# A change to a kernel

A Trainium2 kernel in raw Bass. Each change is traced through the code before it is run; then its result is given, and at the end why.

## The inputs

From the reference program:

~~~python
kernel_name = 'mk_recurrent_d2_jaxref_r8_7eb036'
~~~

The reference program's inputs, by name, type and shape:

~~~text
L0_attn_x: float32 [32, 256, 128]
L0_attn_Wq: float32 [128, 128]
L0_attn_Wk: float32 [128, 128]
L0_attn_Wv: float32 [128, 128]
L0_attn_Wo: float32 [128, 128]
L0_ffn_centroids: float32 [8, 128]
L0_ffn_ln_g: float32 [8, 128]
L0_ffn_ln_b: float32 [8, 128]
L0_ffn_W1: float32 [8, 128, 512]
L0_ffn_b1: float32 [8, 512]
L0_ffn_W2: float32 [8, 512, 128]
L0_ffn_b2: float32 [8, 128]
L1_attn_w_r: float32 [128, 128]
L1_attn_w_k: float32 [128, 128]
L1_attn_w_v: float32 [128, 128]
L1_attn_w_g: float32 [128, 128]
L1_attn_w_o: float32 [128, 128]
L1_attn_time_maa_k: float32 [128]
L1_attn_time_maa_v: float32 [128]
L1_attn_time_maa_r: float32 [128]
L1_attn_time_maa_g: float32 [128]
L1_attn_time_decay: float32 [16]
L1_attn_time_faaaa: float32 [16]
L1_attn_ln_g: float32 [128]
L1_attn_ln_b: float32 [128]
L1_ffn_gate_w: float32 [128, 8]
L1_ffn_gate_b: float32 [8]
L1_ffn_w1: float32 [8, 128, 512]
L1_ffn_b1: float32 [8, 512]
L1_ffn_w2: float32 [8, 512, 128]
L1_ffn_b2: float32 [8, 128]
~~~

## The kernel

This version passes the check below. Parts that the changes do not touch are left out, as marked.

~~~python
from collections import namedtuple
from contextlib import ExitStack
import concourse.bass as bass
from concourse import mybir
ALU = mybir.AluOpType
ACT = mybir.ActivationFunctionType
F32 = mybir.dt.float32
I32 = mybir.dt.int32
U32 = mybir.dt.uint32
AX = mybir.AxisListType
P = 128
B, L, D = 32, 256, 128
TOK = B * L
NT = TOK // P
GT = 4
G = NT // GT
GW = GT * P
E, F = 8, 512
FC = F // P
HEADS, HN = 16, 8
SLOT = 256
HALVES = SLOT // P
CHOICES = (1, 2)
TILES = tuple(TOK * c // SLOT + E - 1 for c in CHOICES)
# ... lines 25 to 38 left out
ENGINES = 5
# ... lines 40 to 44 left out
CREDIT = 2
# ... lines 46 to 58 left out
C_MAA = C_CENT + E
C_GNG = C_MAA + 4
C_GNB = C_GNG + 1
# ... lines 62 to 72 left out
def program(nc, a, out):
    with ExitStack() as ctx:
# ... lines 75 to 81 left out
        S = sb("S", [P, NT, D])
# ... lines 83 to 85 left out
        COLS = sb("COLS", [P, P])
        IDENT = sb("IDENT", [P, P])
# ... lines 88 to 91 left out
        EPSC = sb("EPSC", [P, 3])
# ... lines 93 to 102 left out
        WA = sb("WA", [P, 4, D])
        WT = sb("WT", [P, 5, D])
# ... lines 105 to 108 left out
        TE = sb("TE", [P, MAXT], I32)
# ... lines 110 to 114 left out
        WTS = sb("WTS", [P, 3, NT])
# ... lines 116 to 132 left out
        PS = ctx.enter_context(nc.psum_tensor("PS", [P, 8, 512], F32))
# ... lines 134 to 138 left out
        phase_done = sem("phase_done")
# ... lines 140 to 154 left out
        tiles_made = sem("tiles_made")
# ... lines 156 to 183 left out
        RW = some("a1", "xs_in0 xs_in1 turned xt_made mix_steps mixed kv_proj r_proj g_made k_kept v_kept r_kept "
                        "g_kept kv_made kv_added chunk_steps prod_made red_made gn_steps sq_made "
                        "sd_in sd_made yn_made yt_made ya_made yg_made s_made s_kept pad_zeroed")
        def rounds(eng, first, count, body, ways=2, turns=1):
# ... lines 188 to 191 left out
        def tile_rounds(eng, first, end, body):
            start = first
            while start < WB or (end - start) % WB:
                body(start, start % WB, start // WB)
                start += 1
            rounds(eng, start, end - start, body, WB)
        def hold(eng, s, value):
            eng.wait_ge(s, value)
            eng.sem_inc(passed, 1)
        def arrive(sp):
            sp.sem_inc(phase_done, 1)
        def barrier(eng, n):
            eng.drain().then_inc(phase_done, 1)
            eng.wait_ge(phase_done, ENGINES * n)
        def row(arr, g, j):
            return arr[:, bass.ds(g * GT + j, 1), :].rearrange("p a d -> p (a d)")
        def grp(arr, g):
            return arr[:, bass.ds(g * GT, GT), :]
# ... lines 210 to 228 left out
        N_SM = t3(12, NT)
        MEAN, VAR, SD, RS, NB = 0, 5, 7, 9, 11
# ... lines 231 to 247 left out
        F_D = [t4(HALVES, ROW) for _ in range(WB)]
# ... lines 249 to 252 left out
        F_PAR = [t4(FC + 2) for _ in range(2)]
# ... lines 254 to 260 left out
        M_SM = [t7(9, PT) for _ in range(4)]
# ... lines 262 to 271 left out
        R_G = [t6(GW) for _ in range(2)]
        R_P = [t6(1024), B2[:].rearrange("p e d -> p (e d)")]
        R_Y = [t6(GW) for _ in range(2)]
        R_SQ = t6(GW)
        R_YN = t6(GT, D)
        R_XX = R_YN.rearrange("p a b -> p (a b)")
        R_YG = WA[:].rearrange("p a d -> p (a d)")
        R_SM = t6(4, 64)
# ... lines 280 to 295 left out
        def sp_recurrence(sp):
            def load(i, par, use):
                hold(sp, RW.turned, i + 1)
                sp.dma_start(R_XS[par], grp(XN, i)).then_inc((RW.xs_in0, RW.xs_in1)[par], 16)
# ... lines 300 to 306 left out
        def sp_experts(sp, la):
            f = FF[la]
            def load(t, q, use):
# ... lines 310 to 316 left out
                sp.wait_ge(f.h_made, t + CREDIT - WB + 1)
                load_hidden(sp, la, e, q)
                sp.wait_ge(f.y_made, t + CREDIT - WB + 1)
# ... lines 320 to 330 left out
        def all_stored(sp, la):
            f = FF[la]
            sp.wait_ge(f.y_out0, 16 * HALVES * ((TILES[la] + 1) // 2))
            sp.wait_ge(f.y_out1, 16 * HALVES * (TILES[la] // 2))
        def sp_fetch_y(sp):
            def fetch(g):
                q = g % YB
                if g >= YB:
                    sp.wait_ge(CB[1].u_made, g - YB + CREDIT + 1)
# ... lines 340 to 386 left out
        def pe_norm(pe):
            s = LNS
            def turn(i):
                pe.wait_ge(s.xn_made, i + 1)
                if i >= 2:
                    pe.wait_ge(s.xt_made, i - 1)
                for j in range(PT):
                    last = pe.transpose(PS[:, 2 * (i % 2) + j // GT, j % GT * P:(j % GT + 1) * P],
                                        XN[:, i * PT + j, :], IDENT[:])
                last.then_inc(s.xn_turned, 1)
# ... lines 397 to 415 left out
        def pe_linear_attention(pe):
            def turn(g):
                pe.wait_ge(N0.xn_made, g + 1)
                if g >= LEAD:
                    pe.wait_ge(N0.lg_kept, g)
                for j in range(GT):
                    last = pe.transpose(PS[:, TURN_BANKS[g], j * P:(j + 1) * P], XN[:, g * GT + j, :], IDENT[:])
                last.then_inc(AT.turned, 1)
# ... lines 424 to 473 left out
            def turn_back(g):
                pe.wait_ge(AT.out_made, g + 1)
                pe.wait_ge(AT.s_kept, g)
                for j in range(GT):
                    last = pe.transpose(PS[:, 7, j * P:(j + 1) * P], A_O[:, j, :], IDENT[:])
                last.then_inc(AT.o_turned, 1)
            def final(g):
                pe.wait_ge(AT.ot_kept, g + 1)
                for j in range(GT):
                    last = pe.matmul(PS[:, 7, j * D:(j + 1) * D], A_OT[:, j * P:(j + 1) * P], WA[:, 3, :],
                                     start=True, stop=True)
                last.then_inc(AT.s_made, 1)
            def body(g):
# ... lines 487 to 492 left out
                if g > 0:
                    turn_back(g - 1)
                if g + LEAD < G:
                    turn(g + LEAD)
# ... lines 497 to 499 left out
                if g > 0:
                    final(g - 1)
                if g + LEAD < G:
                    logits(g + LEAD)
            turn(0)
            pe.wait_ge(cols_kept, 1)
            logits(0)
            turn(1)
            turn(2)
# ... lines 509 to 511 left out
            logits(2)
            turn(3)
            logits(3)
            for g in range(G):
# ... lines 516 to 522 stand in the diff
            pe.sem_inc(f.y_made, CREDIT)
            loads = LOADS_BEFORE[la]
            def turn(t, q, use):
                par = q % 2
                if la == 0:
                    pe.wait_ge(E0.scaled, t + 1)
                else:
                    pe.wait_ge(rows_in[q], 16 * (loads[q] + use + 1))
                pe.wait_ge(f.xf_made, t + 1)
                rows = F_D[q][:, :, 0:D] if la else F_Z[par]
                for h in range(HALVES):
                    last = pe.transpose(PS[:, par, h * P:(h + 1) * P], rows[:, h, :], IDENT[:])
                last.then_inc(f.turned, 1)
            def hidden(t, q, use):
                par = q % 2
                pe.wait_ge(w_in[q], 32 * (loads[q] + use + 1))
                pe.wait_ge(f.xf_made, t + CREDIT + 1)
                pe.wait_ge(f.hid_made, t + 1)
                for c in range(FC):
                    last = pe.matmul(PS[:, 2 + 2 * par + c // 2, (c % 2) * SLOT:(c % 2 + 1) * SLOT],
                                     F_W1[q][:, c * P:(c + 1) * P], F_X[par], start=True, stop=True)
                last.then_inc(f.h_made, 1)
            def result(t, q, use):
# ... lines 546 to 551 stand in the diff
                                         F_W2[q][:, c, :], start=(c == 0), stop=(c == FC - 1))
                last.then_inc(f.y_made, 1)
            def body(t, q, use):
# ... lines 555 to 564 stand in the diff
        def pe_recurrence(pe):
            xs_in = (RW.xs_in0, RW.xs_in1)
            pe.sem_inc(RW.turned, CREDIT)
            def turn(g, par, use):
                pe.wait_ge(xs_in[par], 16 * (use + 1))
                pe.wait_ge(RW.xt_made, g)
                if not (isinstance(g, int) and g < 2):
                    pe.wait_ge(RW.g_kept, g - 1)
                for j in range(GT):
                    last = pe.transpose(PS[:, 0, j * P:(j + 1) * P], R_XS[par][:, j, :], IDENT[:])
                last.then_inc(RW.turned, 1)
            def project_kvr(g, first=False):
# ... lines 577 to 579 left out
                if not first:
                    pe.wait_ge(RW.yg_made, g - 2)
                    pe.wait_ge(RW.yn_made, g - 2)
                    pe.wait_ge(RW.s_kept, g - 3 + CREDIT)
                for i in range(3):
                    for j in range(GT):
                        last = pe.matmul(PS[:, 1 + i, j * D:(j + 1) * D], R_MIX[:, i, j * P:(j + 1) * P],
                                         WT[:, i, :], start=True, stop=True)
# ... lines 588 to 590 left out
            def project_g(g):
                pe.wait_ge(RW.xt_made, g + 2 if not isinstance(g, int) or g + 2 <= G else G)
                pe.matmul(PS[:, 0, :], WT[:, 3, :], R_MIX[:, 3, :], start=True, stop=True).then_inc(RW.g_made, 1)
            def chunk(g, par, c):
# ... lines 595 to 599 left out
                for h in range(4):
                    kv = KV[par].rearrange("p (h t q) -> p h t q", t=GT, q=64)[:, 4 * c + h, :, :]
                    ps = PS[:, 4 + 2 * (c % 2) + h // 2, (h % 2) * 256:(h % 2 + 1) * 256]
                    pv = ps.rearrange("p (t q) -> p t q", q=64)
                    pe.matmul(pv, TOEP[:, 4 * c + h, 0:P], kv, start=True, stop=False)
# ... lines 605 to 610 stand in the diff
                pe.wait_ge(RW.k_kept, g + 3 if not isinstance(g, int) or g + 3 <= G else G)
                pe.wait_ge(RW.kv_added, g + 3 if not isinstance(g, int) or g + 3 <= G else G)
                for j in range(GT):
                    last = pe.transpose(PS[:, 1, j * P:(j + 1) * P], R_YN[:, j, :], IDENT[:])
                last.then_inc(RW.yt_made, 1)
            def final(g):
                pe.wait_ge(RW.yg_made, g + 1)
                pe.wait_ge(RW.v_kept, g + 4 if not isinstance(g, int) or g + 4 <= G else G)
                for j in range(GT):
                    last = pe.matmul(PS[:, 2, j * D:(j + 1) * D], R_YG[:, j * P:(j + 1) * P], WT[:, 4, :],
                                     start=True, stop=True)
                last.then_inc(RW.s_made, 1)
            def body(g, par, use, has=(1, 1, 1, 1)):
# ... lines 624 to 630 left out
                if has[0]:
                    final(g - 2)
                if has[3]:
                    turn(g + 2, par, use + 1)
# ... lines 635 to 637 left out
                if has[1]:
                    turn_back(g - 1)
            turn(0, 0, 0)
            turn(1, 1, 0)
            pe_ranks(pe)
            project_kvr(0, True)
# ... lines 644 to 651 stand in the diff
            rounds(eng, 2, G - 4, body, turns=2)
            body(G - 2, (G - 2) % 2, (G - 2) // 2, (1, 1, 1, 0))
            body(G - 1, (G - 1) % 2, (G - 1) // 2, (1, 1, 0, 0))
        def act_merge(act):
            s = LNS
            def root(i):
                act.wait_ge(s.var_made, i + 1)
                nc.scalar.activation(M_SM[i % 4][:, 6, :], M_SM[i % 4][:, 5, :], ACT.Sqrt).then_inc(s.sd_made, 1)
            def apply(i):
                act.wait_ge(s.rs_made, i + 1)
                for j in range(PT):
                    last = nc.scalar.activation(XN[:, i * PT + j, :], X[:, i * PT + j, :], ACT.Identity,
                                                scale=M_SM[i % 4][:, 7, j:j + 1], bias=M_SM[i % 4][:, 8, j:j + 1])
                last.then_inc(s.xn_made, 1)
            def keep(i):
# ... lines 667 to 669 left out
                nc.scalar.activation(M_T[i % 2].rearrange("p (b a) c -> p b (a c)", b=2),
                                     PS[:, 2 * (i % 2):2 * (i % 2) + 2, :], ACT.Copy).then_inc(s.xt_made, 1)
# ... lines 672 to 680 left out
        def act_linear_attention(act):
            def root(b):
                tiles = slice(BATCHES[b][0] * GT, BATCHES[b][1] * GT)
                act.wait_ge(N0.var_made, b + 1)
                nc.scalar.activation(N_SM[:, SD:SD + 2, tiles], N_SM[:, VAR:VAR + 2, tiles], ACT.Sqrt
                                     ).then_inc(N0.sd_made, 1)
            def normalize(g):
                act.wait_ge(N0.rs_made, batch_of(g) + 1)
                for j in range(g * GT, (g + 1) * GT):
                    last = nc.scalar.activation(XN[:, j, :], X[:, j, :], ACT.Identity, scale=N_SM[:, RS, j:j + 1],
                                                bias=N_SM[:, NB, j:j + 1])
                last.then_inc(N0.xn_made, 1)
# ... lines 693 to 708 left out
            def exps(g, par):
# ... lines 710 to 712 left out
                nc.scalar.activation(A_VA[par][:, :, 0:D], kv[:, :, 1, :], ACT.Copy).then_inc(AT.v_made, 1)
                nc.scalar.activation(A_E2.rearrange("p a b -> p (a b)"), PS[:, 1, :], ACT.Exp
                                     ).then_inc(AT.eq_made, 1)
            def keep_out(g):
                act.wait_ge(AT.o_turned, g + 1)
                nc.scalar.activation(A_OT, PS[:, 7, :], ACT.Copy).then_inc(AT.ot_kept, 1)
            def keep_s(g):
                act.wait_ge(AT.s_made, g + 1)
                nc.scalar.activation(S[:, g * GT:(g + 1) * GT, :], PS[:, 7, :].rearrange("p (a d) -> p a d", d=D), ACT.Copy
                                     ).then_inc(AT.s_kept, 1)
            def decays(heads):
                act.wait_ge(lw_made, 2)
                act.wait_ge(expo_made, 1)
                for h in heads:
                    nc.scalar.activation(TOEP[:, h, :], EXPO, ACT.Exp, scale=LW[:, h:h + 1]).then_inc(exp_made, 1)
            def body(g):
# ... lines 729 to 736 left out
                if g + LEAD + 1 < G:
                    normalize(g + LEAD + 1)
# ... lines 739 to 747 left out
            nc.scalar.activation(COLS[:], PS[:, 7, 0:P], ACT.Copy).then_inc(cols_kept, 1)
            normalize(0)
            root(1)
            keep_turned(0)
            normalize(1)
            normalize(2)
# ... lines 754 to 758 left out
            normalize(3)
# ... lines 760 to 762 left out
            normalize(4)
            keep_logits(3)
            for g in range(G):
# ... lines 766 to 772 stand in the diff
                act.wait_ge(rows_in[q], 16 * (use + 1))
                act.wait_ge(f.turned, t + 1)
                for h in range(HALVES):
                    last = nc.scalar.activation(F_Z[q % 2][:, h, :], F_D[q][:, h, 0:D], ACT.Identity,
                                                scale=F_D[q][:, h, D + 1:D + 2])
                last.then_inc(E0.scaled, 1)
            def hidden(t, q):
                par = q % 2
                act.wait_ge(f.h_made, t + CREDIT + 1)
                act.wait_ge(f.par_made, t + 1)
                act.wait_ge(f.y_made, t + 1)
                for c in range(FC):
                    last = nc.scalar.activation(
                        F_H[par][:, c, :], PS[:, 2 + 2 * par + c // 2, (c % 2) * SLOT:(c % 2 + 1) * SLOT],
                        func, bias=F_PAR[par][:, c:c + 1])
                last.then_inc(f.hid_made, 1)
            def silu(t, q):
                act.wait_ge(E0.summed, t + CREDIT + 1)
                nc.scalar.activation(F_Y[q % 2], F_Y[q % 2], ACT.Silu).then_inc(f.y_kept, 1)
            def both(t, q, use):
                scale(t + 2, (q + 2) % WB, use + (q + 2) // WB)
# ... lines 794 to 800 stand in the diff
                scale(t, t, 0)
            hidden(0, 0)
            tile_rounds(act, 1, n - 2, both)
            for t in (n - 2, n - 1):
                hidden(t, t % WB)
                silu(t - 1, (t - 1) % WB)
            silu(n - 1, (n - 1) % WB)
        def act_combine(act):
            b = CB[1]
            def first_choice(g, q, use):
                act.wait_ge(got[q], GOT_BEFORE + 16 * CHOICES[1] * (use + 1))
                act.wait_ge(b.u_made, g + CREDIT - 1)
                for j in range(GT):
                    last = nc.scalar.activation(PS[:, q % 2, j * D:(j + 1) * D], C_Y[q][:, j, :], ACT.Identity,
                                                scale=WTS[:, 0, bass.ds(g * GT + j, 1)])
                last.then_inc(w0_made, 1)
            def silu(g, par):
                act.wait_ge(b.u_made, g + CREDIT + 1)
                act.wait_ge(b.post_steps, g + CREDIT - 1)
                nc.scalar.activation(PS[:, C_SILU + par, :], PS[:, C_TOTAL + par, :], ACT.Silu).then_inc(b.silu_made, 1)
            def body(g, q, use):
                first_choice(g, q, use)
# ... lines 823 to 825 left out
            act.wait_ge(b.u_made, CREDIT)
# ... lines 827 to 832 left out
        def act_recurrence(act):
            def keep_turned(g, par):
                act.wait_ge(RW.turned, g + CREDIT + 1)
                nc.scalar.activation(R_XT[par][:, :, 1:L + 1], PS[:, 0, :].rearrange("p (s t) -> p s t", s=2),
                                     ACT.Copy).then_inc(RW.xt_made, 1)
            def keep_kvr(g, par):
# ... lines 839 to 841 left out
                for ps, dst, s in ((1, R_K, RW.k_kept), (2, R_V, RW.v_kept), (3, R_R[par], RW.r_kept)):
                    if ps == 3:
                        act.wait_ge(RW.r_proj, g + 1)
                    nc.scalar.activation(dst.rearrange("p (h t n) -> p t h n", t=GT, n=HN),
                                         PS[:, ps, :].rearrange("p (t h n) -> p t h n", t=GT, n=HN),
                                         ACT.Copy).then_inc(s, 1)
            def gates(g, par, first=False):
                act.wait_ge(RW.g_made, g + 1)
                if not first:
                    act.wait_ge(RW.yg_made, g - 1)
                nc.scalar.activation(R_G[par], PS[:, 0, :], ACT.Silu).then_inc(RW.g_kept, 1)
            def squares(g, par):
                act.wait_ge(RW.red_made, 4 * g + 4)
                nc.scalar.activation(R_SQ, R_Y[par], ACT.Square).then_inc(RW.sq_made, 1)
            def roots(g):
                act.wait_ge(RW.sd_in, g + 1)
                nc.scalar.activation(R_SM[:, 2, :], R_SM[:, 1, :], ACT.Sqrt, scale=1.0 / HN,
                                     bias=EPSC[:, 2:3]).then_inc(RW.sd_made, 1)
            def affine(g):
# ... lines 861 to 866 stand in the diff
                                     ).then_inc(RW.s_kept, 1)
            def body(g, par, use, has=(1, 1, 1, 1)):
                if has[1]:
# ... lines 870 to 874 left out
                if has[0]:
                    keep_s(g - 2)
                if has[3]:
                    keep_turned(g + 2, par)
                if has[1]:
                    affine(g - 1)
                if has[2]:
                    gates(g + 1, 1 - par, not has[1])
            act.sem_inc(RW.s_kept, CREDIT)
            keep_turned(0, 0)
            keep_turned(1, 1)
            keep_kvr(0, 0)
            gates(0, 0, True)
            all_groups(act, body)
# ... lines 889 to 896 stand in the diff
                v.tensor_tensor(sm[:, 0, :], st[:, :, 1], st[:, :, 4], ALU.add).then_inc(s.ln_steps, k.one())
                v.tensor_tensor(sm[:, 1, :], st[:, :, 1], st[:, :, 4], ALU.subtract)
                v.tensor_tensor(sm[:, 2, :], st[:, :, 2], st[:, :, 5], ALU.add).then_inc(s.ln_steps, k.one())
            def squares():
                v.wait_ge(s.ln_steps, k.all())
                v.scalar_tensor_tensor(out=sm[:, 3, :], in0=sm[:, 1, :], scalar=D / 4.0, in1=sm[:, 1, :],
                                       op0=ALU.mult, op1=ALU.mult).then_inc(s.ln_steps, k.one())
                v.tensor_scalar(sm[:, 0, :], sm[:, 0, :], 0.5, None, ALU.mult).then_inc(s.ln_steps, k.one())
# ... lines 905 to 907 left out
            def variance():
                v.wait_ge(s.ln_steps, k.all())
                v.tensor_scalar(sm[:, 5, :], sm[:, 4, :], 1.0 / D, LN_EPS, ALU.mult, ALU.add
                                ).then_inc(s.var_made, 1)
            return sums, squares, both, variance
        def dve_norm(v):
# ... lines 914 to 920 left out
            def variances(b):
# ... lines 922 to 932 left out
                v.tensor_scalar(sm[MEAN], sm[0], 0.5, None, ALU.mult).then_inc(s.ln_steps, k.one())
# ... lines 934 to 937 left out
                v.tensor_scalar(sm[VAR], sm[4], 1.0 / D, LN_EPS, ALU.mult, ALU.add).then_inc(s.rt_steps, kr.one())
# ... lines 939 to 941 left out
            def scales(b):
                tiles = slice(BATCHES[b][0] * GT, BATCHES[b][1] * GT)
                sm = [N_SM[:, i, tiles] for i in range(12)]
                v.wait_ge(s.sd_made, b + 1)
                v.reciprocal(N_SM[:, RS:RS + 2, tiles], N_SM[:, SD:SD + 2, tiles]).then_inc(s.rt_steps, kr.one())
# ... lines 947 to 977 left out
            def slots(p):
# ... lines 979 to 987 left out
                v.tensor_tensor(D_EQ[:, tiles, :], ranks, D_OH[:, p, PT:2 * PT, :], ALU.mult).then_inc(s.ranks_read, 1)
# ... lines 989 to 1011 left out
        def dve_merge(v, choose):
            b, s = CB[0], LNS
            k = Steps(s.ln_steps, 6)
            def gate(i):
                v.wait_ge(got[i % YB], 16 * (i // YB + 1))
                v.tensor_tensor(M_Y[i], M_Y[i], pair(S, i), ALU.mult).then_inc(b.post_steps, 1)
# ... lines 1018 to 1028 left out
            def inverses(i):
                v.wait_ge(s.sd_made, i + 1)
                v.reciprocal(M_SM[i % 4][:, 7, :], M_SM[i % 4][:, 6, :]).then_inc(b.u_steps, 1)
            def shifts(i):
                sm = M_SM[i % 4]
                v.wait_ge(b.u_steps, i + 1)
                v.scalar_tensor_tensor(out=sm[:, 8, :], in0=sm[:, 0, :], scalar=-1.0, in1=sm[:, 7, :],
                                       op0=ALU.mult, op1=ALU.mult).then_inc(s.rs_made, 1)
            def logits(i):
                v.wait_ge(s.logits_made, i + 1)
                v.tensor_tensor(pair(LG, i), PS[:, 4 + i % 2, 0:PT * E].rearrange("p (t e) -> p t e", e=E),
                                GB[:].unsqueeze(1).to_broadcast([P, PT, E]), ALU.add).then_inc(s.lg_kept, 1)
# ... lines 1041 to 1057 left out
        def dve_route(v):
# ... lines 1059 to 1078 left out
            def chosen():
# ... lines 1080 to 1113 left out
            def tiles():
# ... lines 1115 to 1118 left out
                v.tensor_copy(TE[:], TEF[:]).then_inc(tiles_made, 1)
            names = "choose chosen weights running_totals begins slots tiles"
            return namedtuple("Route", names)(choose, chosen, weights, running_totals, begins, slots, tiles)
        def dve_linear_attention(v):
# ... lines 1123 to 1143 left out
            def divide(g):
# ... lines 1145 to 1148 left out
                v.reciprocal(A_DD, A_DD).then_inc(AT.out_steps, ko.one())
# ... lines 1150 to 1154 left out
            def body(g):
# ... lines 1156 to 1183 left out
                if 8 <= g < 12:
                    for h in range(4 * (g - 8), 4 * (g - 7)):
                        v.wait_ge(toep_cut, h + 1)
                        v.scalar_tensor_tensor(out=TOEP[:, h, 0:P], in0=IDENT[:], scalar=TU[:, h:h + 1],
                                               in1=TOEP[:, h, 0:P], op0=ALU.mult, op1=ALU.add)
# ... lines 1189 to 1205 left out
            for g in range(G):
                body(g)
            wv = WT[:, 1, :].rearrange("p (h m) -> p h m", m=HN)
            v.wait_ge(N0.lg_kept, WEIGHT_AT + 2)
            v.tensor_reduce(WVM[:], wv, AX.X, ALU.add).then_inc(wv_meaned, 1)
# ... lines 1211 to 1217 stand in the diff
            v.sem_inc(f.y_kept, CREDIT)
            if la == 0:
                v.sem_inc(E0.summed, CREDIT)
            def destinations(t, q, use):
                kd.at(t)
                v.wait_ge(rows_in[q], 16 * (LOADS_BEFORE[la][q] + use + 1))
                if not (isinstance(t, int) and t < WB):
                    v.wait_ge((f.y_out0, f.y_out1)[q % 2], 16 * HALVES * (2 * use + q // 2 - 1))
# ... lines 1226 to 1230 left out
                v.tensor_tensor(c, first, TEF[:, bass.ds(t, 1)].to_broadcast([P, HALVES]), ALU.not_equal
                                ).then_inc(f.dst_steps, kd.one())
                v.wait_ge(f.dst_steps, kd.all())
                v.scalar_tensor_tensor(out=c, in0=c, scalar=float(TOK), in1=number, op0=ALU.mult, op1=ALU.add
# ... lines 1235 to 1237 left out
            def inputs(t, q, use):
                par = q % 2
                e = v.value_load(TE[0:1, bass.ds(t, 1)], min_val=0, max_val=E - 1)
                hold(v, f.hid_made, t + 1)
                if la == 0:
                    v.tensor_copy(F_PAR[par][:, FC:FC + 1], COLS[:, bass.ds(e + C_LNG, 1)])
                    v.tensor_copy(F_PAR[par][:, FC + 1:FC + 2], COLS[:, bass.ds(e + C_LNB, 1)])
                v.tensor_copy(F_PAR[par][:, 0:FC], COLS[:, bass.ds(e * FC + C_B1[la], FC)]
                              ).then_inc(f.par_made, 1)
                destinations(t, q, use)
                v.wait_ge(f.turned, t + CREDIT + 1)
                v.wait_ge(f.h_made, t + 1)
                v.wait_ge(f.par_made, t + 1)
                ps = PS[:, par, 0:SLOT]
                if la == 0:
                    v.tensor_scalar(F_X[par], ps, F_PAR[par][:, FC:FC + 1], F_PAR[par][:, FC + 1:FC + 2],
                                    ALU.mult, ALU.add).then_inc(f.xf_made, 1)
                else:
                    v.tensor_copy(F_X[par], ps).then_inc(f.xf_made, 1)
                return e
            def out_bias(e, t, q):
                par = q % 2
                if isinstance(t, int) and t == 0:
                    v.wait_ge(b2_in, 16 * (la + 1))
                b2 = B2[:, bass.ds(e, 1), :]
                if la == 0:
                    hold(v, E0.summed, t + 1)
                    v.tensor_tensor(F_U[par], F_D[q][:, :, 0:D], b2.to_broadcast([P, HALVES, D]), ALU.add
                                    ).then_inc(f.b2_made, 1)
                    return
                hold(v, f.y_kept, t + 1)
                v.tensor_copy(F_B2[par], b2.rearrange("p e d -> p (e d)")).then_inc(f.b2_made, 1)
            def result(t, q, use):
                par = q % 2
                v.wait_ge(f.y_made, t + CREDIT + 1)
                v.wait_ge(f.b2_made, t + 1)
                v.wait_ge(f.dst_steps, kd.per * (t + 1))
                if not (isinstance(t, int) and t < 2):
                    v.wait_ge((f.y_out0, f.y_out1)[par], 16 * HALVES * (2 * use + q // 2))
                ps = PS[:, 6 + par, 0:SLOT].rearrange("p (h d) -> p h d", d=D)
                if la == 0:
                    v.tensor_tensor(F_Y[par], ps, F_U[par], ALU.add).then_inc(E0.summed, 1)
                    return
                v.tensor_tensor(F_Y[par], ps, F_B2[par].unsqueeze(1).to_broadcast([P, HALVES, D]), ALU.add
                                ).then_inc(f.y_kept, 1)
            def body(t, q, use):
# ... lines 1284 to 1290 stand in the diff
            for t in (n - 2, n - 1):
                result(t, t % WB, t // WB)
        def dve_combine(v):
            b = CB[1]
            v.sem_inc(b.u_made, CREDIT)
            v.sem_inc(b.post_steps, CREDIT)
            def total(g, q):
                par = q % 2
                v.wait_ge(w0_made, g + 1)
                v.wait_ge(b.silu_made, g - 1 if not isinstance(g, int) else max(g - 1, 0))
                for j in range(GT):
                    y = slice(j * D, (j + 1) * D)
                    last = v.scalar_tensor_tensor(out=PS[:, C_TOTAL + par, y], in0=C_Y[q][:, GT + j, :],
                                                  scalar=WTS[:, 1, bass.ds(g * GT + j, 1)], in1=PS[:, par, y],
                                                  op0=ALU.mult, op1=ALU.add)
                last.then_inc(b.u_made, 1)
            def gated(g, par):
                v.wait_ge(b.silu_made, g + 1)
                if not (isinstance(g, int) and g < 2):
                    v.wait_ge(b.x_made, g - 1)
                v.tensor_tensor(C_G[par], PS[:, C_SILU + par, :].rearrange("p (a d) -> p a d", d=D), grp(S, g), ALU.mult
                                ).then_inc(b.post_steps, 1)
            def body(g, q, use):
# ... lines 1314 to 1321 left out
        def pool_combine(pool):
            b = CB[1]
            for g in range(G):
                tiles = slice(g * GT, (g + 1) * GT)
                pool.wait_ge(b.post_steps, g + CREDIT + 1)
                pool.tensor_tensor(X[:, tiles, :], C_G[g % 2], X[:, tiles, :], ALU.add).then_inc(b.x_made, 1)
        def dve_recurrence(v, route):
# ... lines 1329 to 1333 left out
            v.sem_inc(RW.prod_made, CREDIT)
# ... lines 1335 to 1348 left out
            def products(g, par, c):
# ... lines 1350 to 1352 left out
                if not (isinstance(g, int) and 4 * g + c < 2):
                    v.wait_ge(RW.red_made, 4 * g + c - 1)
# ... lines 1355 to 1359 left out
            def total(g, par, c):
                v.wait_ge(RW.prod_made, 4 * g + c + 1 + CREDIT)
                v.tensor_reduce(R_Y[par][:, c * P:(c + 1) * P].rearrange("p (a m) -> p a m", m=HN),
                                R_P[c % 2].rearrange("p (a m n) -> p a m n", n=HN, m=HN), AX.X, ALU.add
                                ).then_inc(RW.red_made, 1)
            def sum_squares(g):
                v.wait_ge(RW.sq_made, g + 1)
                v.tensor_reduce(R_SM[:, 1, :], R_SQ.rearrange("p (a m) -> p a m", m=HN), AX.X, ALU.add
                                ).then_inc(RW.sd_in, 1)
            def last_products(g, par):
                v.wait_ge(RW.k_kept, g + 1)
                v.wait_ge(RW.v_kept, g + 1)
                if not (isinstance(g, int) and g < 2):
                    v.wait_ge(RW.chunk_steps, 4 * g - 4)
                for h in range(12, HEADS):
                    kv = KV[par].rearrange("p (h t m n) -> p h t m n", t=GT, m=HN, n=HN)[:, h, :, :, :]
                    k = PS[:, 1, :].rearrange("p (t h n) -> p t h n", t=GT, n=HN)[:, :, h, :]
                    vals = R_V.rearrange("p (h t m) -> p h t m", t=GT, m=HN)[:, h, :, :]
                    last = v.tensor_tensor(kv, k.unsqueeze(2).to_broadcast([P, GT, HN, HN]),
                                           vals.unsqueeze(3).to_broadcast([P, GT, HN, HN]), ALU.mult)
                last.then_inc(RW.kv_added, 1)
            def inverses(g):
                kc.at(g)
                v.wait_ge(RW.sd_made, g + 1)
                v.wait_ge(RW.r_kept, g + 3 if not isinstance(g, int) or g + 3 <= G else G)
                v.reciprocal(PS[:, 3, 0:64], R_SM[:, 2, :]).then_inc(RW.gn_steps, kc.one())
            def normalize(g, par):
                v.wait_ge(RW.gn_steps, kc.all())
                v.tensor_tensor(R_YN.rearrange("p t (h m) -> p h t m", m=HN),
# ... lines 1389 to 1394 stand in the diff
                v.wait_ge(RW.s_made, g)
                v.tensor_tensor(R_YG, PS[:, 1, :], R_G[par], ALU.mult).then_inc(RW.yg_made, 1)
            def body(g, par, use, has=(1, 1, 1, 1)):
# ... lines 1398 to 1409 left out
                if before:
                    inverses(g - 1)
                total(g, par, 2)
                if before:
                    normalize(g - 1, other)
                products(g, par, 3)
                total(g, par, 3)
                if before:
                    gate(g - 1, other)
# ... lines 1419 to 1421 left out
            route.chosen()
# ... lines 1423 to 1426 left out
            route.begins()
            last_products(0, 0)
            route.slots()
# ... lines 1430 to 1438 stand in the diff
            row = lambda n: a[n].rearrange("(o d) -> o d", o=1)
            sp.dma_start(TD[:], row("L1_attn_time_decay").to_broadcast([P, HEADS])).then_inc(td_in, 16)
            def load_x(g):
# ... lines 1442 to 1451 left out
            for c, n in ((C_MAA, "time_maa_k"), (C_MAA + 1, "time_maa_v"), (C_MAA + 2, "time_maa_r"),
                         (C_MAA + 3, "time_maa_g"), (C_GNG, "ln_g"), (C_GNB, "ln_b")):
# ... lines 1454 to 1461 left out
            sp.dma_start(GB[:], row("L1_ffn_gate_b").to_broadcast([P, E])).then_inc(params_in, 16)
            sp.dma_start(TU[:], row("L1_attn_time_faaaa").to_broadcast([P, HEADS])).then_inc(params_in, 16)
# ... lines 1464 to 1481 left out
            arrive(sp)
# ... lines 1483 to 1487 left out
            sp.wait_ge(phase_done, ENGINES)
# ... lines 1489 to 1493 left out
            all_stored(sp, 0)
            sp_fetch_pairs(sp)
            barrier(sp, 2)
# ... lines 1497 to 1503 stand in the diff
                sp.wait_ge(s, G // 2 * 16 * GT * CHOICES[1])
            for t in range(WB):
# ... lines 1506 to 1512 stand in the diff
            sp_fetch_y(sp)
        @block.gpsimd
        def _(pool):
# ... lines 1516 to 1521 left out
            made(pool.affine_select(out=IDENT[:], in_=ONES[:], compare_op=ALU.is_equal, fill=0.0, base=0,
# ... lines 1523 to 1525 left out
            bv = BLOCK[:, 0:D].rearrange("p (h n) -> p h n", n=HN)
            ov = ONES[:].rearrange("p (h n) -> p h n", n=HN)
            made(pool.affine_select(out=bv, in_=ov, compare_op=ALU.is_ge, fill=0.0, base=0,
                                    pattern=[[-HN, HEADS], [0, HN]], channel_multiplier=1))
            made(pool.affine_select(out=bv, in_=bv, compare_op=ALU.is_ge, fill=0.0, base=HN - 1,
                                    pattern=[[HN, HEADS], [0, HN]], channel_multiplier=-1))
            made(pool.affine_select(out=BLOCK[:, D:D + HEADS], in_=ONES[:, 0:HEADS], compare_op=ALU.is_ge, fill=0.0,
                                    base=0, pattern=[[-HN, HEADS]], channel_multiplier=1))
            made(pool.affine_select(out=BLOCK[:, D:D + HEADS], in_=BLOCK[:, D:D + HEADS], compare_op=ALU.is_ge,
                                    fill=0.0, base=HN - 1, pattern=[[HN, HEADS]], channel_multiplier=-1))
# ... lines 1536 to 1555 left out
            barrier(pool, 1)
            pool_store_y(pool, 0)
            barrier(pool, 2)
            def kv_products(g, par):
# ... lines 1560 to 1562 left out
                for c in range(3):
                    of_heads = slice(c * HEADS, (c + 1) * HEADS)
                    k = R_K.rearrange("p (a n) -> p a n", n=HN)[:, of_heads, :]
                    vals = R_V.rearrange("p (a m) -> p a m", m=HN)[:, of_heads, :]
                    pool.tensor_tensor(
                        KV[par].rearrange("p (a m n) -> p a m n", n=HN, m=HN)[:, of_heads, :, :],
                        k.unsqueeze(2).to_broadcast([P, HEADS, HN, HN]),
                        vals.unsqueeze(3).to_broadcast([P, HEADS, HN, HN]), ALU.mult).then_inc(RW.kv_made, 1)
# ... lines 1571 to 1579 left out
            for g in range(G):
                if g + 1 < G:
                    kv_products(g + 1, (g + 1) % 2)
                if g == 0:
                    pool.wait_ge(slots_made, 1)
# ... lines 1585 to 1591 stand in the diff
        def _(pe):
            pe.wait_ge(consts_made, 1)
            pe.wait_ge(cols_in, COL_PARAMS)
            pe.transpose(PS[:, 7, 0:P], ROWS, IDENT[:]).then_inc(cols_turned, 1)
            pe_linear_attention(pe)
            barrier(pe, 1)
            pe_experts(pe, 0)
# ... lines 1599 to 1606 stand in the diff
            nc.scalar.activation(LW[:], TD[:], ACT.Exp).then_inc(lw_made, 1)
            act_linear_attention(act)
            barrier(act, 1)
            act_experts(act, 0, ACT.Relu)
# ... lines 1611 to 1618 stand in the diff
            v.memset(ROWS, 0.0).then_inc(rows_zeroed, 1)
            v.memset(EMPTY, 0.0).then_inc(rows_zeroed, 1)
            v.memset(D_OH, 0.0)
            v.memset(D_RUN[:, 0, :], 0.0)
            for par in range(2):
                v.memset(A_VA[par][:, :, D:D + HEADS], 1.0)
            v.wait_ge(lw_made, 1)
            v.tensor_scalar(LW[:], LW[:], 1.0e4, -1.0, ALU.min, ALU.mult).then_inc(lw_made, 1)
            dve_linear_attention(v)
            barrier(v, 1)
            dve_experts(v, 0)
            route = dve_route(v)
# ... lines 1631 to 1638 stand in the diff
        'L0_ffn_ln_b', 'L0_ffn_W1', 'L0_ffn_b1', 'L0_ffn_W2', 'L0_ffn_b2', 'L1_attn_w_r', 'L1_attn_w_k',
        'L1_attn_w_v', 'L1_attn_w_g', 'L1_attn_w_o', 'L1_attn_time_maa_k', 'L1_attn_time_maa_v',
        'L1_attn_time_maa_r', 'L1_attn_time_maa_g', 'L1_attn_time_decay', 'L1_attn_time_faaaa', 'L1_attn_ln_g',
        'L1_attn_ln_b', 'L1_ffn_gate_w', 'L1_ffn_gate_b', 'L1_ffn_w1', 'L1_ffn_b1', 'L1_ffn_w2', 'L1_ffn_b2']
def kernel(**inputs):
# ... lines 1644 to 1649 left out
    for name in _INS:
        arr = _np.ascontiguousarray(inputs[name])
# ... lines 1652 to 1657 left out
~~~

## The check

Each version is built for the chip and then run in the instruction-level simulator with its race detector on. The run must end, and the outputs must be finite and agree with the reference within bounds. A version can fail by a data race, a semaphore race, a deadlock, NaN or inf, wrong values, a read of memory that it has not written, or a refusal by the build. The simulator fills memory that was never written with NaN and refuses most reads of bytes that still belong to an earlier tile.

## Change 1, to the kernel above

~~~diff
--- before.py
+++ after.py
@@ -516,7 +516,7 @@
                 body(g)
             turn_back(G - 1)
             final(G - 1)
-        def pe_experts(pe, la):
+        def pe_experts(pe, la, last_turn=None, last_final=None):
             f, n = FF[la], TILES[la]
             pe.sem_inc(f.turned, CREDIT)
             pe.sem_inc(f.h_made, CREDIT)
@@ -546,6 +546,8 @@
                 par = q % 2
                 pe.wait_ge(f.hid_made, t + CREDIT + 1)
                 pe.wait_ge(f.y_kept if la else E0.summed, t + 1)
+                if la and isinstance(t, int) and t == 1:
+                    pe.wait_ge(RW.s_kept, CREDIT + G)
                 for h in range(HALVES):
                     for c in range(FC):
                         last = pe.matmul(PS[:, 6 + par, h * D:(h + 1) * D], F_H[par][:, c, h * P:(h + 1) * P],
@@ -555,10 +557,20 @@
                 turn(t + 1, (q + 1) % WB, use + (q + 1) // WB)
                 hidden(t, q, use)
                 result(t - 1, (q - 1) % WB, use + (q - 1) // WB)
+            if la:
+                pe.wait_ge(RW.g_kept, G)
             turn(0, 0, 0)
             turn(1, 1, 0)
+            if la:
+                pe.wait_ge(RW.s_kept, CREDIT + G - 1)
             hidden(0, 0, 0)
-            tile_rounds(pe, 1, n - 1, body)
+            if la:
+                last_turn()
+                turn(2, 2, 0)
+                hidden(1, 1, 0)
+                last_final()
+                result(0, 0, 0)
+            tile_rounds(pe, 1 + la, n - 1, body)
             hidden(n - 1, (n - 1) % WB, (n - 1) // WB)
             for t in (n - 2, n - 1):
                 result(t, t % WB, t // WB)
@@ -605,6 +617,17 @@
                     last = pe.matmul(pv[:, 1::2, :], TOEP[:, 4 * c + h, P:2 * P], kv[:, 0::2, :],
                                      start=False, stop=True)
                 last.then_inc(RW.chunk_steps, 1)
+            def last_turn():
+                pe.wait_ge(RW.yn_made, G)
+                for j in range(GT):
+                    last = pe.transpose(PS[:, 7, j * P:(j + 1) * P], R_YN[:, j, :], IDENT[:])
+                last.then_inc(RW.yt_made, 1)
+            def last_final():
+                pe.wait_ge(RW.yg_made, G)
+                for j in range(GT):
+                    last = pe.matmul(PS[:, 7, j * D:(j + 1) * D], R_YG[:, j * P:(j + 1) * P], WT[:, 4, :],
+                                     start=True, stop=True)
+                last.then_inc(RW.s_made, 1)
             def turn_back(g):
                 pe.wait_ge(RW.yn_made, g + 1)
                 pe.wait_ge(RW.yg_made, g)
@@ -644,8 +667,7 @@
             project_g(0)
             all_groups(pe, body)
             final(G - 2)
-            turn_back(G - 1)
-            final(G - 1)
+            pe_experts(pe, 1, last_turn, last_final)
         def all_groups(eng, body):
             body(0, 0, 0, (0, 0, 1, 1))
             body(1, 1, 0, (0, 1, 1, 1))
@@ -766,7 +788,7 @@
                 body(g)
             keep_out(G - 1)
             keep_s(G - 1)
-        def act_experts(act, la, func):
+        def act_experts(act, la, func, last_affine=None, last_keep=None):
             f = FF[la]
             act.sem_inc(f.hid_made, CREDIT)
             def scale(t, q, use):
@@ -794,7 +816,11 @@
                 hidden(t, q)
                 silu(t - 1, (q - 1) % WB)
             if la:
-                tile_rounds(act, 0, TILES[la], lambda t, q, use: hidden(t, q))
+                hidden(0, 0)
+                last_affine()
+                hidden(1, 1)
+                last_keep()
+                tile_rounds(act, 2, TILES[la], lambda t, q, use: hidden(t, q))
                 return
             n = TILES[0]
             for t in range(3):
@@ -861,6 +887,14 @@
                 act.wait_ge(RW.yt_made, g + 1)
                 nc.scalar.activation(PS[:, 1, :], PS[:, 1, :], ACT.Identity, scale=COLS[:, C_GNG:C_GNG + 1],
                                      bias=COLS[:, C_GNB:C_GNB + 1]).then_inc(RW.ya_made, 1)
+            def last_affine():
+                act.wait_ge(RW.yt_made, G)
+                nc.scalar.activation(PS[:, 7, :], PS[:, 7, :], ACT.Identity, scale=COLS[:, C_GNG:C_GNG + 1],
+                                     bias=COLS[:, C_GNB:C_GNB + 1]).then_inc(RW.ya_made, 1)
+            def last_keep():
+                act.wait_ge(RW.s_made, G)
+                nc.scalar.activation(grp(S, G - 1), PS[:, 7, :].rearrange("p (a d) -> p a d", d=D), ACT.Copy
+                                     ).then_inc(RW.s_kept, 1)
             def keep_s(g):
                 hold(act, RW.s_made, g + 1)
                 nc.scalar.activation(grp(S, g), PS[:, 2, :].rearrange("p (a d) -> p a d", d=D), ACT.Copy
@@ -889,8 +923,7 @@
             squares(G - 1, (G - 1) % 2)
             keep_s(G - 2)
             roots(G - 1)
-            affine(G - 1)
-            keep_s(G - 1)
+            act_experts(act, 1, ACT.Gelu, last_affine, last_keep)
         def variance_stages(v, s, k, st, sm):
             def sums():
                 v.wait_ge(s.ln_steps, k.all())
@@ -1211,7 +1244,7 @@
             v.wait_ge(wv_meaned, 1)
             v.scalar_tensor_tensor(out=wv, in0=WVM[:].unsqueeze(2).to_broadcast([P, HEADS, HN]), scalar=-1.0 / HN,
                                    in1=wv, op0=ALU.mult, op1=ALU.add)
-        def dve_experts(v, la):
+        def dve_experts(v, la, last_normalize=None, last_gate=None):
             f, n = FF[la], TILES[la]
             kd = Steps(f.dst_steps, 3 if la else 1)
             v.sem_inc(f.xf_made, CREDIT)
@@ -1284,7 +1317,14 @@
                 e = inputs(t + 1, (q + 1) % WB, use + (q + 1) // WB)
                 result(t - 1, (q - 1) % WB, use + (q - 1) // WB)
                 out_bias(e, t + 1, (q + 1) % WB)
-            chosen = [inputs(t, t, 0) for t in range(2)]
+            if la:
+                hold(v, tiles_made, 1)
+                chosen = [inputs(0, 0, 0)]
+                last_normalize()
+                chosen.append(inputs(1, 1, 0))
+                last_gate()
+            else:
+                chosen = [inputs(t, t, 0) for t in range(2)]
             for t in range(2):
                 out_bias(chosen[t], t, t)
             tile_rounds(v, 1, n - 1, body)
@@ -1389,6 +1429,19 @@
                                 R_Y[par].rearrange("p (h t m) -> p h t m", t=GT, m=HN),
                                 PS[:, 3, 0:64].rearrange("p (h t) -> p h t", t=GT).unsqueeze(3)
                                 .to_broadcast([P, HEADS, GT, HN]), ALU.mult).then_inc(RW.yn_made, 1)
+            def last_normalize():
+                inv = R_SM[:, 3, :]
+                v.wait_ge(RW.sd_made, G)
+                v.reciprocal(inv, R_SM[:, 2, :]).then_inc(RW.gn_steps, 1)
+                v.wait_ge(RW.gn_steps, G)
+                v.tensor_tensor(R_YN.rearrange("p t (h m) -> p h t m", m=HN),
+                                R_Y[(G - 1) % 2].rearrange("p (h t m) -> p h t m", t=GT, m=HN),
+                                inv.rearrange("p (h t) -> p h t", t=GT).unsqueeze(3)
+                                .to_broadcast([P, HEADS, GT, HN]), ALU.mult).then_inc(RW.yn_made, 1)
+            def last_gate():
+                v.wait_ge(RW.ya_made, G)
+                v.wait_ge(RW.s_made, G - 1)
+                v.tensor_tensor(R_YG, PS[:, 7, :], R_G[(G - 1) % 2], ALU.mult).then_inc(RW.yg_made, 1)
             def gate(g, par):
                 v.wait_ge(RW.ya_made, g + 1)
                 v.wait_ge(RW.g_kept, g + 1)
@@ -1430,9 +1483,7 @@
             all_groups(v, body)
             route.tiles()
             sum_squares(G - 1)
-            inverses(G - 1)
-            normalize(G - 1, (G - 1) % 2)
-            gate(G - 1, (G - 1) % 2)
+            dve_experts(v, 1, last_normalize, last_gate)
         block = ctx.enter_context(nc.Block())
         @block.sync
         def _(sp):
@@ -1497,7 +1548,6 @@
             sp_recurrence(sp)
             sp.wait_ge(RW.chunk_steps, 4 * (G - 1))
             sp.wait_ge(tiles_made, 1)
-            arrive(sp)
             for t in range(2):
                 first_weights(sp, 1, t)
             for s in (SC.sent0, SC.sent1):
@@ -1506,7 +1556,7 @@
                 load_rows(sp, 1, t, t)
             for t in range(2, WB):
                 first_weights(sp, 1, t)
-            sp.wait_ge(phase_done, 3 * ENGINES)
+            sp.wait_ge(RW.red_made, 4 * G)
             load_b2(sp, 1)
             sp_experts(sp, 1)
             all_stored(sp, 1)
@@ -1585,7 +1635,6 @@
                 send(g)
             for par in range(2):
                 pool.wait_ge(rows_sent[par], G // 2 * 16 * GT * CHOICES[1])
-            barrier(pool, 3)
             pool_store_y(pool, 1)
             pool_combine(pool)
         @block.tensor
@@ -1599,8 +1648,6 @@
             pe_norm(pe)
             barrier(pe, 2)
             pe_recurrence(pe)
-            barrier(pe, 3)
-            pe_experts(pe, 1)
         @block.scalar
         def _(act):
             act.wait_ge(td_in, 16)
@@ -1611,8 +1658,6 @@
             act_merge(act)
             barrier(act, 2)
             act_recurrence(act)
-            barrier(act, 3)
-            act_experts(act, 1, ACT.Gelu)
             act_combine(act)
         @block.vector
         def _(v):
@@ -1631,8 +1676,6 @@
             dve_merge(v, route.choose)
             barrier(v, 2)
             dve_recurrence(v, route)
-            barrier(v, 3)
-            dve_experts(v, 1)
             route.weights()
             dve_combine(v)
 _INS = ['L0_attn_x', 'L0_attn_Wq', 'L0_attn_Wk', 'L0_attn_Wv', 'L0_attn_Wo', 'L0_ffn_centroids', 'L0_ffn_ln_g',
~~~

### Trace

1. Hunks in order.
- `pe_experts` gains two callbacks. For la=1 it gains waits on `RW.g_kept`, `RW.s_kept` and a peeled trip for tiles 0 and 1. Banks 0 to 7.
- PE `last_turn`/`last_final` use bank 7 in place of banks 1 and 2. PE then calls the experts directly.
- ACT peels `hidden(0)` and `hidden(1)`, and `last_affine`/`last_keep` use bank 7.
- DVE peels `inputs(0)` and `inputs(1)`. `last_normalize` puts the inverse in `R_SM[:, 3, :]`, and `last_gate` reads bank 7.
- SP drops `arrive` and replaces the phase wait by `red_made >= 4 * G`. Pool, PE, ACT and DVE drop barrier 3.

G = 64/4 = 16, CREDIT = 2, n = TILES[1] = 64+7 = 71.

2. Removed barrier: does any later wait still count it? Each engine loses exactly one arrival and SP's `wait_ge(phase_done, 3 * ENGINES)` goes too. The printed code has only barriers 1 and 2 left, at 5 and 10, with `arrive(sp)` for the first still present. Counts agree.

3. Can the engines block one another? Walk from the end of group 15.
- DVE: `sum_squares(15)` raises `sd_in` to 16. `dve_experts` then posts the `xf_made` and `y_kept` credits.
- ACT: `roots(15)` raises `sd_made` to 16, then `hid_made` gets 2.
- PE: after `final(14)` it posts credits, sees `g_kept >= 16` (`gates(15)` ran in body 14), and runs turns 0 and 1, needing `xf_made >= 1` and 2. `turned` becomes 4.
- DVE `inputs(0)`: `hid_made >= 1`, `turned >= 3`, `h_made >= 1`, all met; `xf_made` = 3.
- PE `hidden(0)`: `s_kept >= 17`, which is credit 2 plus keeps 0..14; `keep_s(14)` is ahead of `roots(15)` on ACT. `h_made` = 3.
- ACT `hidden(0)`: `h_made >= 3`, `par_made >= 1`, `y_made >= 1`; `hid_made` = 3.
- DVE `last_normalize`: `sd_made >= 16`; `yn_made` = 16. PE `last_turn` proceeds, ACT `last_affine` sees `yt_made` = 16.
- DVE `inputs(1)`: `hid_made >= 2`, `turned >= 4`; `xf_made` = 4. PE `turn(2)` needs 3, `hidden(1)` needs 4. ACT `hidden(1)` needs `h_made` 4.
- DVE `last_gate` needs `ya_made` 16 and `s_made` 15. PE `last_final` needs `yg_made` 16, and ACT `last_keep` needs `s_made` 16.
- PE `result(0)` needs `hid_made` 3 and `y_kept` 1. No cycle, as DVE does not wait for `result(0)` before `last_gate`.

4. Tile loops. PE starts at 2, so body(2) does turn 3, hidden 2, result 1; turns 0 to 2, hiddens 0 and 1 and result 0 were peeled. The special wait tests `isinstance(t, int) and t == 1`: is that t an integer? `body(2)` comes from the Python loop if WB > 2, which `first_weights` for two tiles and `range(2, WB)` support, so t-1 is the integer 1. The loop peels while `start < WB or (end - start) % WB`, so the looped part begins where it did. ACT starts at 2, end 71, likewise. DVE is unchanged from 1. No tile is lost or repeated.

5. Banks 0 and 1. `turn(0)` overwrites bank 0, last read by `gates(15)`; `g_kept >= G` closes it. `turn(1)` overwrites bank 1, which held k of group 15, then the yt/ya of group 14. `turn_back(14)` waited for `k_kept` and `kv_added` at 16, and `final(14)` waited for `yg_made >= 15`, so the gate's read has ended.

6. Banks 2 and 3, from `hidden(0)`. Bank 2 was last read by `keep_s(14)`, closed by `s_kept >= 17`. Bank 3 held the inverse for `normalize(14)`; `turn_back(14)` waited for `yn_made >= 15`. The new inverse no longer goes to bank 3, so it cannot meet the matmul.

7. Banks 4 to 7. Chunks alternate 4,5 and 6,7; the last readers are `products(15, 2)` and `products(15, 3)`. `last_turn` waits `yn_made >= 16`, whose chain runs through `sd_made`, `sq_made` and `red_made` 64, and the last total follows `prod_made`. `hidden(1)` on banks 4 and 5 and `result(0)` on bank 6 come later on PE. Inside bank 7: transpose, ACT affine, DVE gate, matmul, ACT copy are chained by yt, ya, yg, s_made. The next writer is `result(1)`, which waits `s_kept >= 18`: credit plus 16 keeps. Each bank has a closing wait.

8. New SBUF accesses. `R_SM = t6(4, 64)` has row 3; it is written by the reciprocal before `gn_steps` is waited. Is G the right value? `inverses` gives one step for groups 0..14, so the new one makes 16, unless an unseen line also steps `kc`; nothing printed does. Both SBUF inputs of the multiply span 128 partitions and share a start quadrant. `R_YN` is overwritten after `gate(14)` waited for `ya_made` 15, hence after the transpose of group 14. `R_YG` is guarded by `s_made >= 15`. `last_gate` has no `g_kept` wait; PE waited for `g_kept >= 16` before `turn(0)`, and DVE waited for `turned` 3, so `R_G[1]` is ordered.

9. `TE` by `value_load`: the DVE sequencer reads what a DVE copy wrote. The Trainium skill's VectorE page says a same-engine read-after-write is not safe by program order. `hold(v, tiles_made, 1)` waits on that copy's completion, and the copy reads `TEF` as well, which orders its use in `destinations`.

10. B2 aliases `R_P[1]`. SP loads it after `red_made >= 64`, the completion of the last `total`, its last reader. DVE reads it after `b2_in`. S of group 15 is read by `gated` much later; `s_kept` 18 goes through PE `result(1)` and `y_made` to DVE.

11. Pool: it waits for `rows_sent` itself, and SP waits for all sends before loading rows. `pool_store_y(pool, 1)` body is left out; its stores need expert results anyway, and printed `result` waits give the producers.

12. Do `F_X`, `F_H`, `F_PAR` share bytes with `R_Y`, `R_YN`, `R_SM` or `R_G`, live during tiles 0 and 1? The arena lines are left out. Row and weight buffers were already filled before the old barrier, but the activation buffers were not. `F_PAR` is `t4` and the R buffers are `t6`; their bases are unseen. By `inputs(0)`, KV, `R_P`, `R_K`, `R_V` and the mix buffers are dead, so only the few R buffers named matter. This stays open and is the main risk.

13. Weighing: counts, banks and the order across engines all close on printed lines. The riskiest visible access is the reuse of bank 7 by `result(1)`, closed by `pe.wait_ge(RW.s_kept, CREDIT + G)`. The remaining doubt is arena overlap, which could show as a data race or as wrong values. The forecast is a pass.

Verdict before the run: it passes the check (chance of passing: 76 in 100).

### Result

The version passed the check.

## Why change 1 passed

A near version failed with a data race:

~~~text
RaceCondition: Single-core race (core 0)
READ(TE) without proper synchronization with prior op WRITE(TE) which is DVE instruction #1206, but this READ is only synchronized with DVE instructions through #1205.
Prior Instruction I-7741 : DVE TensorCopy wait:S[rt_steps_1]>=40 out=[dt.int32@TE_set:[[71, 128], [1, 71]]] in=[dt.float32@TEF_set:[[71, 128], [1, 71]]]  update:S[tiles_made]++1
Current Instruction I-7747 : DVE TensorLoad out=[R[DVE_tmp_load_TE_7746]] in=[dt.int32@TE_set:[[71, 1], [1, 1]]] 
~~~

From that version to this one:

~~~diff
--- before.py
+++ after.py
@@ -547,4 +547,6 @@
                 pe.wait_ge(f.hid_made, t + CREDIT + 1)
                 pe.wait_ge(f.y_kept if la else E0.summed, t + 1)
+                if la and isinstance(t, int) and t == 1:
+                    pe.wait_ge(RW.s_kept, CREDIT + G)
                 for h in range(HALVES):
                     for c in range(FC):
@@ -560,4 +562,6 @@
             turn(0, 0, 0)
             turn(1, 1, 0)
+            if la:
+                pe.wait_ge(RW.s_kept, CREDIT + G - 1)
             hidden(0, 0, 0)
             if la:
@@ -1315,4 +1319,5 @@
                 out_bias(e, t + 1, (q + 1) % WB)
             if la:
+                hold(v, tiles_made, 1)
                 chosen = [inputs(0, 0, 0)]
                 last_normalize()
~~~

The easiest break is `TE`. Its writer is `v.tensor_copy(TE[:], TEF[:]).then_inc(tiles_made, 1)` on DVE, and its first reader on that engine is `v.value_load(TE[0:1, bass.ds(t, 1)], ...)` in `inputs`. In the passing kernel `barrier(v, 3)` stood between them and drained the engine. With that barrier gone, `hold(v, tiles_made, 1)` waits for the copy's own completion.

The near version lacks that line. Its message names the pair: WRITE(TE) by I-7741, DVE instruction #1206, and the load I-7747, synchronized only through #1205. The deciding rule, that program order on DVE does not cover this read, comes from the message. The VectorE page says the same of data reads after writes on one engine.

The near version also lacks two PE waits, and its message says nothing of them. `CREDIT + G - 1` is 17, so `keep_s(14)` has read bank 2 before `hidden(0)` writes it. `CREDIT + G` is 18, so `last_keep` has read bank 7 before `result(1)` writes it. Without these waits, bank races are likely (not run): `hid_made` at 4 covers ACT `hidden(1)` but not `last_keep`, which follows it.

On a chip. No chip run of this version is shown, and a pass in the simulator leaves that open.

The trace in hindsight. Step 9 decided it: it ties the first `value_load` to `tiles_made`, the exact pair in the near version's message. Steps 6 and 7 close banks 2 and 7 with the other two added waits; the recounts 17 and 18 hold. The engine walk in step 3 also recounts correctly.

Step 12 rested on left-out arena lines and was left open; the pass settles, for the simulator, that no overlap raced there. Step 7's last readers, step 8's count of `gn_steps` and step 11's Pool stores also rested partly on unprinted lines, and the pass agrees with them.

To carry over. When a barrier between two phases is removed, look for values that one engine both wrote before it and reads after it, including register loads such as `value_load`, and require a wait that covers the writer's completion, or an explicit drain. Then do the same for each PSUM bank that the next phase reuses.
